# A change to a kernel

A Trainium2 kernel in raw Bass. Each change is traced through the code before it is run; then its result is given, and at the end why.

## The inputs

From the reference program:

~~~python
kernel_name = 'mk_macaron_d1_jaxref_r8_f296b4'
~~~

The reference program's inputs, by name, type and shape:

~~~text
L0_attn_x: float32 [4, 512, 128]
L0_attn_wq: float32 [128, 16, 64]
L0_attn_bq: float32 [16, 64]
L0_attn_wk: float32 [128, 16, 64]
L0_attn_bk: float32 [16, 64]
L0_attn_wv: float32 [128, 16, 64]
L0_attn_bv: float32 [16, 64]
L0_attn_wo: float32 [16, 64, 128]
L0_attn_bo: float32 [128]
L0_ffn_gate_w: float32 [128, 8]
L0_ffn_gate_b: float32 [8]
L0_ffn_w1: float32 [8, 128, 512]
L0_ffn_b1: float32 [8, 512]
L0_ffn_w2: float32 [8, 512, 128]
L0_ffn_b2: float32 [8, 128]
L0_ffn_ln_g: float32 [128]
L0_ffn_ln_b: float32 [128]
~~~

## The kernel

This version passes the check below. Parts that the changes do not touch are left out, as marked.

~~~python
from contextlib import ExitStack
import concourse.bass as bass
from concourse import mybir
ALU = mybir.AluOpType
ACT = mybir.ActivationFunctionType
F32 = mybir.dt.float32
F32R = mybir.dt.float32r
AX_X = mybir.AxisListType.X
P = 128
TILES = 16
TB = 8
BLK = TB * P
BANK = 512
E = 8
HC = 4
HP = 8
NB = 4
ST = 4
WU = 11
TEMP = 0.9
LN_EPS = 1e-5
ATT_EPS = 1e-6
FAR = -3.0e38
LAG = 2
HS = LAG + 1
FFN1, ATT, FFN2 = 0, 1, 2
def timeline():
    t = []
    unfinished = []
    def feature(*st):
        t.append(st)
        if st[0] == "K":
            t.append(("V", *st[1:]))
        finish()
        unfinished.append(("Kf" if st[0] == "K" else "Qf", *st[1:]))
    def finish():
        while unfinished:
            t.append(unfinished.pop())
    def rank(r, b, first, last):
        t.extend(("rank", r, b, i) for i in range(first, last))
    def ffn(r, first, between):
        for k in range(first, 2 * E * HC):
            b, s = divmod(k, E * HC)
            t.append(("up", r, b, s))
            t.extend(between.get((b, s), ()))
            if k >= LAG:
                t.append(("down", r, *divmod(k - LAG, E * HC)))
            t.append(("low", r, b, s))
        t.extend(("down", r, *divmod(k, E * HC)) for k in range(2 * E * HC - LAG, 2 * E * HC))
    t += [("W", 0), ("stats", FFN1, 0), ("bias",), ("norm", FFN1, 0), ("W0",), ("W", 1), ("xT", FFN1, 0, "C"),
          ("gate", FFN1, 0, "C")]
    rank(FFN1, 0, 0, 2)
    between = {(0, HC * e): [("W", e + 2)] for e in range(E)}
    between[0, 0] += [("rank", FFN1, 0, 2), ("rank", FFN1, 0, 3), ("probs", FFN1, 0)]
    between[0, 1] = [("probsT", FFN1, 0, "C")]
    between[0, 30] = [("W", 10)]
    between[0, 6] = [("stats", FFN1, 1)]
    between[0, 7] = [("norm", FFN1, 1)]
    between[0, 9] = [("xT", FFN1, 1, "C")]
    between[0, 10] = [("gate", FFN1, 1, "C")]
    for i in range(4):
        between.setdefault((0, 12 + i), []).append(("rank", FFN1, 1, i))
    between[0, 17] = [("probs", FFN1, 1)]
    between[0, 18] = [("probsT", FFN1, 1, "C")]
    between[1, 2] = [("kvbias",)]
    between[1, 4] = [("accT", FFN1, 0, "C")]
    between[1, 7] = [("addin", FFN1, 0)]
    between[1, 10] = [("stats", ATT, 0)]
    between[1, 12] = [("norm", ATT, 0)]
    between[1, 14] = [("xT", ATT, 0, "C")]
    ffn(FFN1, 0, between)
    t.append(("attention",))
    feature("K", 0, 0)
    feature("K", 0, 1)
    feature("Q", 0, 0)
    t += [("kv", 0, 0), ("accT", FFN1, 1, "A")]
# ... lines 77 to 84 left out
    t += [("kv", 0, 3), ("kvout", 0)]
    for n in range(NB - 1):
        m = n + 1
        feature("K", m, 0)
        t += [("kvT", n), ("den", n), ("denz", n, 0)]
        feature("K", m, 1)
        t += [("kv", m, 0), ("denz", n, 1), ("G", n)]
        feature("K", m, 2)
        t += [("kv", m, 1), ("z", n, 0), ("z", n, 1), ("out", n, 0)]
        feature("Q", m, 0)
        t += [("z", n, 2), ("out", n, 1)]
        feature("Q", m, 1)
        t += [("z", n, 3), ("out", n, 2)]
        feature("K", m, 3)
        feature("Q", m, 2)
        t += [("out", n, 3), ("outc", n), ("kv", m, 2)]
        if n == 0:
            t += [("stats", ATT, 1)]
        feature("Q", m, 3)
        if n == 0:
            t += [("norm", ATT, 1), ("xT", ATT, 1, "A")]
        if n == 2:
            t += [("xT", FFN2, 0, "A")]
        t += [("oT", n), ("kv", m, 3), ("kvout", m)]
        if n == 1:
            t += [("stats", FFN2, 0), ("norm", FFN2, 0)]
    n = NB - 1
    finish()
    t += [("gate", FFN2, 0, "A"), ("kvT", n), ("den", n), ("denz", n, 0), ("denz", n, 1), ("G", n)]
    rank(FFN2, 0, 0, 2)
    t += [("z", n, 0), ("z", n, 1), ("out", n, 0)]
    rank(FFN2, 0, 2, 4)
    t += [("z", n, 2), ("out", n, 1), ("probs", FFN2, 0), ("z", n, 3), ("out", n, 2), ("probsT", FFN2, 0, "A"), ("out", n, 3),
          ("outc", n), ("oT", n), ("ffn2",)]
    between = {(0, 2): [("stats", FFN2, 1)], (0, 4): [("norm", FFN2, 1)], (0, 6): [("xT", FFN2, 1, "C")],
               (0, 7): [("gate", FFN2, 1, "C")], (0, 14): [("probs", FFN2, 1)], (0, 15): [("probsT", FFN2, 1, "C")],
               (1, 4): [("accT", FFN2, 0, "C")], (1, 7): [("addin", FFN2, 0)]}
    for i in range(4):
        between[0, 10 + i] = [("rank", FFN2, 1, i)]
    ffn(FFN2, 0, between)
    t += [("accT", FFN2, 1, "C"), ("addin", FFN2, 1)]
    return t
def kernel_body(nc: bass.Bass, x_in, wq, bq, wk, bk, wv, bv, wo, bo, gate_w, gate_b,
                        w1, b1, w2, b2, ln_g, ln_b, out):
    steps = timeline()
    place, ring_use, uses, kinds = {}, {}, {"A": 0, "C": 0}, {}
    feature_use = {}
    for st in steps:
# ... lines 133 to 141 left out
            feature_use[st] = len(feature_use)
    assert set(place) == set(steps) and len(place) == len(steps)
    at = {st: i for i, st in enumerate(steps)}
    c_uses_before_attention = sum(1 for st, (r, _) in ring_use.items() if r == "C" and at[st] < at[("attention",)])
    ctx = ExitStack()
    with ctx:
        def sb(name, shape, dt=F32, scope=ctx):
            return scope.enter_context(nc.sbuf_tensor(name, shape, dt))
        def sem(name):
            return ctx.enter_context(nc.semaphore(name))
# ... lines 152 to 164 left out
        ksum = sb("ksum", [P, HP * 16])
# ... lines 166 to 190 left out
        probs = sb("probs", [P, E, TB])
# ... lines 192 to 194 left out
        hh = sb("hh", [P, HS, BLK], F32R, scope=ffn_only)
        hid = sb("hid", [P, 2, BLK], scope=ffn_only)
        hl = sb("hl", [P, HS, BLK], F32R, scope=ffn_only)
# ... lines 198 to 201 left out
        R = sb("R", [P, 2, 2 * BANK])
        X = sb("X", [P, 2, 2 * BANK])
        km = sb("km", [P, 2, 2 * BANK])
        qm = sb("qm", [P, HP, BANK])
        z2 = sb("z2", [48, BANK], F32R)
        oT = acc[:, 0, 0:BANK]
        zr = oT[0:16, :]
        psA = ctx.enter_context(nc.psum_tensor("psA", [P, 2, 2 * BANK], F32))
        psB = ctx.enter_context(nc.psum_tensor("psB", [P, 2, BANK], F32))
        psC = ctx.enter_context(nc.psum_tensor("psC", [P, 2, BANK], F32))
        table = nc.dram_tensor("gate_table", [4, E * TB, P], F32, kind="Internal").ap()
        def ps(st):
            ring, n = ring_use[st]
            return psA[:, n % 2, :] if ring == "A" else psC[:, :, :].rearrange("p a n -> p (a n)")
        def kv_ps(c):
            t = psB[:, c // 3, :] if c < 6 else psC[:, 0, :]
            return t[:, (c % 3) * (P + 1):(c % 3 + 1) * (P + 1)]
        x_loaded = [sem("x_loaded0"), sem("x_loaded1")]
        small_loaded = sem("small_loaded")
        ln_loaded = sem("ln_loaded")
        rows_loaded = sem("rows_loaded")
        att_loaded = sem("att_loaded")
# ... lines 224 to 229 left out
        w_ready = sem("w_ready")
        gw_ready = sem("gw_ready")
        cols_ready = sem("cols_ready")
        full = {"A": sem("fullA"), "C": sem("fullC")}
        b_full = sem("b_full")
        b_free = sem("b_free")
# ... lines 236 to 247 left out
        hl_ready = sem("hl_ready")
        down_done = sem("down_done")
        gated_ready = sem("gated_ready")
        acc_added = sem("acc_added")
# ... lines 252 to 255 left out
        feature_ready = sem("feature_ready")
        v_ready = sem("v_ready")
        kv_done = sem("kv_done")
        kvd_ready = sem("kvd_ready")
        kvT_ready = sem("kvT_ready")
        G_ready = sem("G_ready")
        den_full = sem("den_full")
        den_read = sem("den_read")
        z_ready = sem("z_ready")
        qz_ready = sem("qz_ready")
        out_done = sem("out_done")
# ... lines 267 to 269 left out
        def wait_full(eng, st):
            ring, n = ring_use[st]
            eng.wait_ge(full[ring], n + 1)
        def wait_left(eng, st):
            kind, a = st[0], st[1:]
            done, n = {
                "bias": (cols_ready, 1),
                "xT": (xT_ready, place[st] + 1),
                "gate": (logits_read, place[st] + 1),
                "probsT": (pT_ready, place[st] + 1),
                "up": (hid_ready, place[st] + 1),
                "accT": (acc_in_tok, place[st] + 1),
                "K": (R_ready, place[st] + 1),
                "V": (v_ready, place[st] + 1),
                "Q": (X_ready, feature_use.get(st, 0) + 1),
                "kvT": (kvT_ready, place[st] + 1),
                "G": (G_ready, place[st] + 1),
                "z": (qz_ready, place[st] + 1),
                "oT": (x_ready, x_writes.get(st, 0)),
            }[kind]
            eng.wait_ge(done, n)
        def wait_free(eng, st):
            ring, n = ring_use[st]
            slots = 2 if ring == "A" else 1
            if n >= slots:
                wait_left(eng, used_by[ring, n - slots])
        def expert_no(r, b, e):
            return (2 * (r == FFN2) + b) * E + e
        def blocks_before(r, b):
            return 2 * (r == FFN2) + b
        def x_parts(r, b):
            return {FFN1: None, ATT: ("addin", FFN1, b), FFN2: ("oT", 2 * b + 1)}[r]
        def xT_place(r, b):
            return place[next(st for st in place if st[:3] == ("xT", r, b))]
        def last_use(*kinds_blocks):
            return max(n for st, (ring, n) in ring_use.items() if ring == "A" and any(st[:len(k)] == k for k in kinds_blocks)) + 1
        x_writes = {}
        for st in steps:
# ... lines 308 to 310 left out
        for st in steps:
# ... lines 312 to 317 left out
        def _(sp):
            x_v = x_in.rearrange("n (t p) d -> p (n t) d", p=P)
            out_v = out.rearrange("n (t p) d -> p (n t) d", p=P)
            w2_v = w2.rearrange("e (c k) d -> e k c d", k=P)
            att_w = [w.rearrange("d h m -> d (h m)") for w in (wq, wk, wv)]
            sp.dma_start(x[:, 0:TB, :], x_v[:, 0:TB, :]).then_inc(x_loaded[0], 16)
            sp.dma_start(gw[:, :], gate_w).then_inc(small_loaded, 16)
            sp.dma_start(gb[:, :], gate_b.partition_broadcast(P)).then_inc(small_loaded, 16)
            sp.dma_start(rows[0:32, :], b1.rearrange("e (c k) -> (e c) k", k=P)).then_inc(rows_loaded, 16)
            sp.dma_start(rows[32:40, :], b2).then_inc(rows_loaded, 16)
            sp.dma_start(rows[40:48, :], bq.rearrange("(c j) m -> c (j m)", j=2)).then_inc(rows_loaded, 16)
            sp.dma_start(rows[48:49, :], bo.rearrange("(a d) -> a d", a=1)).then_inc(rows_loaded, 16)
            for st in steps:
                kind, a = st[0], st[1:]
                if kind == "W":
                    u, = a
                    if u >= 2:
                        sp.wait_ge(w_ready, u - 1)
                    s = stage[:, u % 2, :, :]
                    if u < E:
                        sp.dma_start(s[:, 0, :], w1[u]).then_inc(stage_loaded[u % 2], 16)
                        sp.dma_start(s[:, 1, :].rearrange("k (c d) -> k c d", c=HC), w2_v[u]).then_inc(stage_loaded[u % 2], 16)
                    else:
                        sp.dma_start(s.rearrange("p a n -> p (a n)"), att_w[u - E]).then_inc(stage_loaded[u % 2], 32)
                    if u == 1:
                        sp.dma_start(x[:, TB:TILES, :], x_v[:, TB:TILES, :]).then_inc(x_loaded[1], 16)
                        sp.dma_start(gain[:, :], ln_g.partition_broadcast(P)).then_inc(ln_loaded, 16)
                        sp.dma_start(shift[:, :], ln_b.partition_broadcast(P)).then_inc(ln_loaded, 16)
                    if u == 8:
                        sp.dma_start(wo_sb[:, :, :], wo.rearrange("(c j) m d -> (j m) c d", j=2)).then_inc(att_loaded, 16)
                elif kind == "kvbias":
                    sp.wait_ge(w_ready, WU)
                    sp.dma_start(bkv[:, 0, :], bk.rearrange("h m -> (h m)").partition_broadcast(P)).then_inc(att_loaded, 16)
                    sp.dma_start(bkv[:, 1, :], bv.rearrange("h m -> (h m)").partition_broadcast(P)).then_inc(att_loaded, 16)
                elif kind == "probsT":
                    n = place[st]
                    sp.wait_ge(pT_ready, n + 1)
                    sp.dma_start(table[n], pT[:, :]).then_inc(table_stored, 16)
                elif kind == "down" and a[2] % HC == 0:
                    r, b, s = a
                    e = s // HC
                    g = expert_no(r, b, e)
                    sp.wait_ge(table_stored, 16 * (blocks_before(r, b) + 1))
                    if g >= 2:
                        sp.wait_ge(b_free, 2 * (g - 1))
                    row = table[blocks_before(r, b), e * TB:(e + 1) * TB, :].rearrange("t p -> (t p)")
                    sp.dma_start(pb[:, g % 2, :], row.partition_broadcast(P)).then_inc(pb_loaded[g % 2], 16)
                elif kind == "ffn2":
                    sp.wait_ge(out_done, NB * HP // 2)
                elif kind == "addin" and a[0] == FFN2:
                    b = a[1]
                    sp.wait_ge(x_ready, x_writes[st])
                    sp.dma_start(out_v[:, b * TB:(b + 1) * TB, :], x[:, b * TB:(b + 1) * TB, :]).then_inc(stored, 16)
            sp.wait_ge(stored, 32)
        @block.tensor
        def _(pe):
            def split3(o, ah, al, bh, bl, start, stop):
                nc.tensor.matmul(o, ah, bh, start=start, stop=False)
                nc.tensor.matmul(o, ah, bl, start=False, stop=False)
                return nc.tensor.matmul(o, al, bh, start=False, stop=stop)
            for st in steps:
# ... lines 379 to 384 left out
                    nc.tensor.transpose(ps(st)[:, 0:49], rows[:, :], ident[0:49, 0:49]).then_inc(full["C"], 1)
# ... lines 386 to 425 left out
                elif kind == "down":
# ... lines 427 to 435 left out
                    for j in range(2):
                        cs = slice(j * BANK, (j + 1) * BANK)
                        if c == 0 and g > 0:
                            pe.wait_ge(b_free, 2 * (g - 1) + j + 1)
                        last = split3(psB[:, j, :], wh, wl, hh[:, k % HS, cs], hl[:, k % HS, cs], c == 0, c == HC - 1)
                        if c == HC - 1 and j == 0:
                            last.then_inc(b_full, 1)
                    last.then_inc(down_done, 1)
                elif kind == "accT":
                    r, b, ring = a
# ... lines 446 to 469 left out
                elif kind == "kv":
# ... lines 471 to 474 left out
                    if i == 0 and n == 0:
                        pe.wait_ge(b_free, 2 * 2 * E)
                        wait_left(pe, last_c)
                    if i == 0 and n > 0:
                        pe.wait_ge(kvd_ready, n)
                    for c in range(HP):
                        last = nc.tensor.matmul(kv_ps(c), km[:, ti % 2, c * P:(c + 1) * P], vt[:, ti % 2, c, :],
                                                start=(i == 0 and c % 3 == 0), stop=(i == ST - 1), skip_group_check=True)
                    last.then_inc(kv_done, 1)
                elif kind == "kvT":
                    n, = a
# ... lines 486 to 489 left out
                elif kind == "G":
                    n, = a
                    pe.wait_ge(kvT_ready, n + 1)
                    pe.wait_ge(att_loaded, 48)
                    for c in range(HP):
                        last = nc.tensor.matmul(ps(st)[:, c * P:(c + 1) * P], kvTs[:, c, :], wo_sb[:, c, :], start=True, stop=True)
                    last.then_inc(full["A"], 1)
                elif kind == "den":
                    n, = a
                    pe.wait_ge(kvd_ready, n + 1)
                    pe.wait_ge(feature_ready, feature_use[("Q", n, 3)] + 1)
                    if n > 0:
                        pe.wait_ge(oT_ready, n)
                    for c in range(HP):
                        last = nc.tensor.matmul(psC[0:16, 1, :], ksum[:, 16 * c:16 * (c + 1)], qm[:, c, :],
                                                start=(c == 0), stop=(c == HP - 1))
                    last.then_inc(den_full, 1)
                elif kind == "z":
                    n, j = a
# ... lines 509 to 513 left out
                elif kind == "out":
                    n, j = a
                    pe.wait_ge(qz_ready, HP // 2 * n + j + 1)
                    pe.wait_ge(G_ready, n + 1)
                    if j == 0:
                        pe.wait_ge(den_read, n + 1)
                    for c in (2 * j, 2 * j + 1):
                        last = nc.tensor.matmul(psC[:, 1, :], Gs[:, c, :], qm[:, c, :], start=(c == 0), stop=(c == HP - 1))
                    last.then_inc(out_done, 1)
                elif kind == "oT":
                    n, = a
# ... lines 525 to 529 left out
        def _(act):
            for st in steps:
# ... lines 532 to 550 left out
                elif kind == "up":
                    r, b, s = a
                    k = blocks_before(r, b) * E * HC + s
                    if k == 0:
                        act.wait_ge(cols_ready, 1)
                        act.wait_ge(consts_ready, 1)
                    wait_full(act, st)
                    if k >= HS:
                        act.wait_ge(down_done, k - HS + 1)
                    if k >= 2:
                        act.wait_ge(hl_ready, k - 1)
                    bias = cols[:, s:s + 1]
                    nc.scalar.activation(hh[:, k % HS, :], ps(st), ACT.Gelu, bias=bias)
                    nc.scalar.activation(hid[:, k % 2, :], ps(st), ACT.Gelu, bias=bias).then_inc(hid_ready, 1)
                elif kind == "accT":
                    r, b, ring = a
                    wait_full(act, st)
                    earlier = [s2 for s2 in steps[:at[st]] if s2[0] == "xT"]
                    act.wait_ge(full[ring_use[earlier[-1]][0]], ring_use[earlier[-1]][1] + 1)
                    if place[st]:
                        act.wait_ge(x_ready, x_writes[[s2 for s2 in steps[:at[st]] if s2[0] == "addin"][-1]])
                    nc.scalar.copy(tok[:, :, :].rearrange("p t d -> p (t d)"), ps(st)).then_inc(acc_in_tok, 1)
                elif kind == "attention":
                    act.wait_ge(down_done, 2 * E * HC)
                    act.wait_ge(hl_ready, 2 * E * HC)
                    act.wait_ge(acc_added, 2 * E)
                    act.wait_ge(w_ready, WU)
                elif kind == "K":
                    n, i = a
                    k = feature_use[st]
                    act.wait_ge(R_ready, ST * n + i + 1)
                    if k >= 2:
                        act.wait_ge(feature_ready, k - 1)
                    nc.scalar.activation(X[:, k % 2, :], R[:, k % 2, :], ACT.Exp)
                    nc.scalar.activation(R[:, k % 2, :], R[:, k % 2, :], ACT.Relu).then_inc(X_ready, 1)
# ... lines 586 to 596 left out
                elif kind == "kvout":
                    n, = a
                    act.wait_ge(kv_done, ST * (n + 1))
                    act.wait_ge(consts_ready, 1)
                    if n > 0:
                        act.wait_ge(den_full, n)
                    for hf in range(2):
                        ps_ = slice(64 * hf, 64 * hf + 64)
                        B3 = psB[ps_, :, 0:3 * (P + 1)].rearrange("p a (c m) -> p a c m", c=3)
# ... lines 606 to 612 left out
                elif kind == "kvT":
                    n, = a
                    wait_full(act, st)
                    nc.scalar.copy(kvTs[:, :, :].rearrange("p c m -> p (c m)"), ps(st)).then_inc(kvT_ready, 1)
                elif kind == "G":
                    n, = a
                    wait_full(act, st)
                    if n > 0:
                        act.wait_ge(out_done, HP // 2 * n)
                    nc.scalar.copy(Gs[:, :, :].rearrange("p c m -> p (c m)"), ps(st)).then_inc(G_ready, 1)
                elif kind == "outc":
                    n, = a
                    act.wait_ge(out_done, HP // 2 * (n + 1))
                    if n > 0:
                        act.wait_ge(full["A"], ring_use[("oT", n - 1)][1] + 1)
                    nc.scalar.activation(oT[:, :], psC[:, 1, :], ACT.Identity, bias=cols[:, 48:49]).then_inc(oT_ready, 1)
                elif kind == "ffn2":
                    act.wait_ge(out_done, NB * HP // 2)
                    act.wait_ge(full["A"], ring_use[("oT", NB - 1)][1] + 1)
        @block.vector
        def _(dve):
            link_count = [0]
            def link(ins):
                link_count[0] += 1
                ins.then_inc(dve_chain, 1)
                dve.wait_ge(dve_chain, link_count[0])
            def block_stats(src):
                for t in range(TB):
                    last = nc.vector.bn_stats(bst[:, t, :], src(t))
                link(last)
                for t in range(TB):
                    last = nc.vector.bn_aggr(mv[:, t, :], bst[:, t, :])
                last.then_inc(stats_ready, 1)
            def bc(v):
                return v.unsqueeze(2).to_broadcast([P, TB, E])
            for st in steps:
                kind, a = st[0], st[1:]
                if kind == "W" and a[0] == 0:
                    dve.wait_ge(small_loaded, 32)
                    link(nc.vector.tensor_copy(gwh[:, :], gw[:, :]))
                    nc.vector.tensor_tensor(gwl[:, :], gw[:, :], gwh[:, :].bitcast(F32), ALU.subtract).then_inc(gw_ready, 2)
                elif kind == "stats":
# ... lines 655 to 712 left out
                elif kind == "low":
                    r, b, s = a
                    k = blocks_before(r, b) * E * HC + s
                    dve.wait_ge(hid_ready, k + 1)
                    if k >= HS:
                        dve.wait_ge(down_done, k - HS + 1)
                    nc.vector.tensor_tensor(hl[:, k % HS, :], hid[:, k % 2, :], hh[:, k % HS, :].bitcast(F32),
                                            ALU.subtract).then_inc(hl_ready, 1)
                elif kind == "down" and a[2] % HC == HC - 1:
                    r, b, s = a
# ... lines 723 to 726 left out
                    if e == 0 and (r, b) != (FFN1, 0) and (r, b) != (FFN1, 1):
                        pr = ("accT", FFN1, b, "A" if b else "C")
                        dve.wait_ge(full[pr[3]], ring_use[pr][1] + 1)
                    if g >= 2:
                        dve.wait_ge(acc_added, g - 1)
                    for j in range(2):
                        cs = slice(j * BANK, (j + 1) * BANK)
# ... lines 734 to 745 left out
                elif kind == "addin":
# ... lines 747 to 755 left out
                    xb = x[:, b * TB:(b + 1) * TB, :]
                    dve.wait_ge(x_shifted, blocks_before(r, b) + 1)
                    nc.vector.tensor_tensor(xb, xb, tok[:, :, :], ALU.add).then_inc(x_ready, 1)
                elif kind == "attention":
                    dve.wait_ge(down_done, 2 * E * HC)
                    dve.wait_ge(acc_added, 2 * E)
                    dve.wait_ge(w_ready, WU)
                    dve.wait_ge(att_loaded, 48)
                    link(nc.vector.memset(z2[:, :].bitcast(F32), 0.0))
                elif kind == "K":
                    n, i = a
                    k = feature_use[st]
                    wait_full(dve, st)
                    if k >= 2:
                        dve.wait_ge(feature_ready, k - 1)
                    nc.vector.tensor_tensor(R[:, k % 2, :], ps(st), bkv[:, 0, :], ALU.add).then_inc(R_ready, 1)
                elif kind == "V":
                    n, i = a
# ... lines 774 to 779 left out
                elif kind in ("Kf", "Qf"):
                    n, i = a
                    k = feature_use[(kind[0], n, i)]
                    dve.wait_ge(X_ready, k + 1)
                    if kind == "Kf":
                        ti = ST * n + i
                        if ti >= 2:
                            dve.wait_ge(kv_done, ti - 1)
                        dst = km[:, ti % 2, :]
                    else:
                        if n > 0:
                            dve.wait_ge(out_done, HP // 2 * (n - 1) + i + 1)
                        dst = qm[:, 2 * i:2 * i + 2, :].rearrange("p c n -> p (c n)")
                    nc.vector.scalar_tensor_tensor(dst, X[:, k % 2, :], 1.0, R[:, k % 2, :], ALU.min, ALU.add)\
                        .then_inc(feature_ready, 1)
                elif kind == "denz":
                    n, hf = a
                    if hf == 0:
                        dve.wait_ge(den_full, n + 1)
                        if n > 0:
                            dve.wait_ge(full["A"], ring_use[("oT", n - 1)][1] + 1)
                        nc.vector.tensor_scalar(zr[:, :], psC[0:16, 1, :], ATT_EPS, None, ALU.add).then_inc(den_read, 1)
                        dve.wait_ge(den_read, n + 1)
                    cs = slice(hf * BANK // 2, (hf + 1) * BANK // 2)
                    link(nc.vector.reciprocal(zr[:, cs], zr[:, cs]))
                    if hf == 0 and n > 0:
                        dve.wait_ge(full["A"], ring_use[("z", n - 1, 3)][1] + 1)
                    link(nc.vector.tensor_copy(z2[0:16, cs], zr[:, cs]))
                    last = nc.vector.tensor_tensor(z2[32:48, cs], zr[:, cs], z2[0:16, cs].bitcast(F32), ALU.subtract)
# ... lines 809 to 815 left out
                elif kind == "oT":
                    n, = a
                    wait_full(dve, st)
                    xb = x[:, ST * n:ST * (n + 1), :]
                    nc.vector.tensor_tensor(xb, xb, ps(st)[:, 0:BANK].rearrange("p (t d) -> p t d", t=ST),
                                            ALU.add).then_inc(x_ready, 1)
                elif kind == "ffn2":
                    dve.wait_ge(out_done, NB * HP // 2)
        @block.gpsimd
        def _(pool):
            link_count = [0]
            def link(ins):
                link_count[0] += 1
                ins.then_inc(pool_chain, 1)
                pool.wait_ge(pool_chain, link_count[0])
            link(nc.gpsimd.memset(ident[:, :], 0.0))
            link(nc.gpsimd.affine_select(out=ident[:, :], in_=ident[:, :], compare_op=ALU.not_equal, fill=1.0, base=0,
                                         pattern=[[-1, P]], channel_multiplier=1))
            nc.gpsimd.memset(half[:, :], -0.5)
            link(nc.gpsimd.memset(hid[0:48, 0, :], 0.0))
            for row in (0, 32):
                v = hid[0:48, 0, :].rearrange("k (c j m) -> k c j m", c=HP, j=2)
                link(nc.gpsimd.affine_select(out=v, in_=v, compare_op=ALU.not_equal, fill=1.0, base=-row,
                                             pattern=[[-2, HP], [-1, 2], [0, P // 2]], channel_multiplier=1))
            nc.gpsimd.tensor_copy(pick[:, :, :].rearrange("k c m -> k (c m)"), hid[0:48, 0, :])
            for e in range(E):
                nc.gpsimd.memset(order[:, e:e + 1], float(E - e))
            nc.gpsimd.memset(vt[:, :, :, P:P + 1], 1.0)
            nc.gpsimd.memset(ksum[:, :], 0.0)
            nc.gpsimd.memset(kvd[:, :, :], 0.0).then_inc(consts_ready, 1)
            for st in steps:
                kind, a = st[0], st[1:]
                if kind in ("stats", "accT"):
                    n = sum(s2[0] in ("accT", "stats") for s2 in steps[:at[st]])
                    pool.wait_ge(stats_ready, n + 1)
                    link(nc.gpsimd.tensor_scalar(ve[:, :], mv[:, :, 1], LN_EPS, 1.0, ALU.add, ALU.mult))
                    nc.gpsimd.tensor_tensor(rstd[:, :], ve[:, :], half[:, :], ALU.pow).then_inc(rstd_ready, 1)
                    if kind == "stats" and st[1:] == (FFN1, 0):
                        pool.wait_ge(ln_loaded, 32)
                        link(nc.gpsimd.tensor_scalar(gain[:, :], gain[:, :], 0.5, 1.0, ALU.mult, ALU.mult))
                        link(nc.gpsimd.tensor_scalar(shift[:, :], shift[:, :], 0.5, 1.0, ALU.mult, ALU.mult))
                if kind == "W" and a[0] > 0:
                    u, = a
                    pool.wait_ge(stage_loaded[u % 2], 32 * (u // 2 + 1))
                    s = stage[:, u % 2, :, :]
                    h, l = (Wh[:, u, :, :], Wl[:, u, :, :]) if u < E else (
                        Ah[:, u - E, :].rearrange("p (a n) -> p a n", a=2), Al[:, u - E, :].rearrange("p (a n) -> p a n", a=2))
                    link(nc.gpsimd.tensor_copy(h, s))
                    if u == 1:
                        pool.wait_ge(w_ready, 1)
                    nc.gpsimd.tensor_tensor(l, s, h.bitcast(F32), ALU.subtract).then_inc(w_ready, 1)
                elif kind == "norm" and a[0] != ATT:
                    r, b = a
                    pool.wait_ge(tok_ready, tok_writes[st])
                    xb = x[:, b * TB:(b + 1) * TB, :]
                    nc.gpsimd.tensor_tensor(xb, xb, shift[:, :].unsqueeze(1).to_broadcast([P, TB, P]), ALU.add)\
                        .then_inc(x_shifted, 1)
                elif kind == "down" and a[2] % HC == HC - 1:
                    r, b, s = a
                    e = s // HC
                    g = expert_no(r, b, e)
                    pool.wait_ge(b_free, 2 * (g + 1))
                    if g:
                        pool.wait_ge(acc_added, g)
                    if e == 0:
                        pool.engine_nop().then_inc(acc_added, 1)
                    else:
                        nc.gpsimd.tensor_tensor(acc[:, b, :], acc[:, b, :], gated[:, g % 2, :], ALU.add).then_inc(acc_added, 1)
_INS = ['L0_attn_x', 'L0_attn_wq', 'L0_attn_bq', 'L0_attn_wk', 'L0_attn_bk', 'L0_attn_wv', 'L0_attn_bv', 'L0_attn_wo',
        'L0_attn_bo', 'L0_ffn_gate_w', 'L0_ffn_gate_b', 'L0_ffn_w1', 'L0_ffn_b1', 'L0_ffn_w2', 'L0_ffn_b2',
        'L0_ffn_ln_g', 'L0_ffn_ln_b']
_OUTS = [((4, 512, 128), 'float32')]
def kernel(**inputs):
# ... lines 889 to 894 left out
    for name in _INS:
        a = _np.ascontiguousarray(inputs[name])
        arrays[f"in_{name}_dram"] = a
        args.append(nc.dram_tensor(f"in_{name}_dram", a.shape, _mybir.dt.from_np(a.dtype), kind="ExternalInput").ap())
    for i, (shape, dtype) in enumerate(_OUTS):
        dt = _mybir.dt.from_np(_np.dtype(dtype))
        args.append(nc.dram_tensor(f"out_{i}_dram", shape, dt, kind="ExternalOutput").ap())
# ... lines 902 to 906 left out
~~~

## The check

Each version is built for the chip and then run in the instruction-level simulator with its race detector on. The run must end, and the outputs must be finite and agree with the reference within bounds. A version can fail by a data race, a semaphore race, a deadlock, NaN or inf, wrong values, a read of memory that it has not written, or a refusal by the build. The simulator fills memory that was never written with NaN and refuses most reads of bytes that still belong to an earlier tile.

## Change 1, to the kernel above

~~~diff
--- before.py
+++ after.py
@@ -38,7 +38,7 @@
             t.append(unfinished.pop())
     def rank(r, b, first, last):
         t.extend(("rank", r, b, i) for i in range(first, last))
-    def ffn(r, first, between):
+    def ffn(r, between, first=0):
         for k in range(first, 2 * E * HC):
             b, s = divmod(k, E * HC)
             t.append(("up", r, b, s))
@@ -46,8 +46,7 @@
             if k >= LAG:
                 t.append(("down", r, *divmod(k - LAG, E * HC)))
             t.append(("low", r, b, s))
-        t.extend(("down", r, *divmod(k, E * HC)) for k in range(2 * E * HC - LAG, 2 * E * HC))
-    t += [("W", 0), ("stats", FFN1, 0), ("bias",), ("norm", FFN1, 0), ("W0",), ("W", 1), ("xT", FFN1, 0, "C"),
+    t += [("W", 0), ("stats", FFN1, 0), ("norm", FFN1, 0), ("xT", FFN1, 0, "C"), ("W0",), ("W", 1), ("bias",),
           ("gate", FFN1, 0, "C")]
     rank(FFN1, 0, 0, 2)
     between = {(0, HC * e): [("W", e + 2)] for e in range(E)}
@@ -57,20 +56,21 @@
     between[0, 6] = [("stats", FFN1, 1)]
     between[0, 7] = [("norm", FFN1, 1)]
     between[0, 9] = [("xT", FFN1, 1, "C")]
-    between[0, 10] = [("gate", FFN1, 1, "C")]
+    between[0, 11] = [("gate", FFN1, 1, "C")]
     for i in range(4):
         between.setdefault((0, 12 + i), []).append(("rank", FFN1, 1, i))
     between[0, 17] = [("probs", FFN1, 1)]
-    between[0, 18] = [("probsT", FFN1, 1, "C")]
+    between[0, 19] = [("probsT", FFN1, 1, "C")]
     between[1, 2] = [("kvbias",)]
     between[1, 4] = [("accT", FFN1, 0, "C")]
     between[1, 7] = [("addin", FFN1, 0)]
     between[1, 10] = [("stats", ATT, 0)]
     between[1, 12] = [("norm", ATT, 0)]
     between[1, 14] = [("xT", ATT, 0, "C")]
-    ffn(FFN1, 0, between)
-    t.append(("attention",))
-    feature("K", 0, 0)
+    ffn(FFN1, between)
+    b_last = E * HC - 1
+    t += [("K", 0, 0), ("down", FFN1, 1, b_last - 1), ("V", 0, 0), ("down", FFN1, 1, b_last)]
+    unfinished.append(("Kf", 0, 0))
     feature("K", 0, 1)
     feature("Q", 0, 0)
     t += [("kv", 0, 0), ("accT", FFN1, 1, "A")]
@@ -85,24 +85,29 @@
     t += [("kv", 0, 3), ("kvout", 0)]
     for n in range(NB - 1):
         m = n + 1
+        finish()
         feature("K", m, 0)
-        t += [("kvT", n), ("den", n), ("denz", n, 0)]
+        t += [("kvT", n)]
+        finish()
+        t += [("den", n, 0), ("denz", n, 0), ("den", n, 1), ("kv", m, 0), ("denz", n, 1)]
         feature("K", m, 1)
-        t += [("kv", m, 0), ("denz", n, 1), ("G", n)]
+        t += [("G", n), ("z", n, 0)]
         feature("K", m, 2)
-        t += [("kv", m, 1), ("z", n, 0), ("z", n, 1), ("out", n, 0)]
+        t += [("out", n, 0), ("z", n, 1), ("kv", m, 1)]
         feature("Q", m, 0)
-        t += [("z", n, 2), ("out", n, 1)]
+        t += [("out", n, 1), ("z", n, 2)]
         feature("Q", m, 1)
-        t += [("z", n, 3), ("out", n, 2)]
+        t += [("out", n, 2), ("z", n, 3)]
+        feature("Q", m, 2)
+        if n == 0:
+            t += [("stats", ATT, 1)]
         feature("K", m, 3)
-        feature("Q", m, 2)
         t += [("out", n, 3), ("outc", n), ("kv", m, 2)]
         if n == 0:
-            t += [("stats", ATT, 1)]
+            t += [("norm", ATT, 1)]
         feature("Q", m, 3)
         if n == 0:
-            t += [("norm", ATT, 1), ("xT", ATT, 1, "A")]
+            t += [("xT", ATT, 1, "A")]
         if n == 2:
             t += [("xT", FFN2, 0, "A")]
         t += [("oT", n), ("kv", m, 3), ("kvout", m)]
@@ -110,19 +115,20 @@
             t += [("stats", FFN2, 0), ("norm", FFN2, 0)]
     n = NB - 1
     finish()
-    t += [("gate", FFN2, 0, "A"), ("kvT", n), ("den", n), ("denz", n, 0), ("denz", n, 1), ("G", n)]
+    t += [("gate", FFN2, 0, "A"), ("den", n, 0)]
     rank(FFN2, 0, 0, 2)
-    t += [("z", n, 0), ("z", n, 1), ("out", n, 0)]
+    t += [("denz", n, 0), ("den", n, 1)]
     rank(FFN2, 0, 2, 4)
-    t += [("z", n, 2), ("out", n, 1), ("probs", FFN2, 0), ("z", n, 3), ("out", n, 2), ("probsT", FFN2, 0, "A"), ("out", n, 3),
-          ("outc", n), ("oT", n), ("ffn2",)]
-    between = {(0, 2): [("stats", FFN2, 1)], (0, 4): [("norm", FFN2, 1)], (0, 6): [("xT", FFN2, 1, "C")],
-               (0, 7): [("gate", FFN2, 1, "C")], (0, 14): [("probs", FFN2, 1)], (0, 15): [("probsT", FFN2, 1, "C")],
+    t += [("probs", FFN2, 0), ("denz", n, 1), ("kvT", n), ("G", n), ("probsT", FFN2, 0, "A"), ("up", FFN2, 0, 0),
+          ("z", n, 0), ("z", n, 1), ("low", FFN2, 0, 0), ("out", n, 0), ("z", n, 2), ("out", n, 1), ("z", n, 3),
+          ("up", FFN2, 0, 1), ("out", n, 2), ("out", n, 3), ("low", FFN2, 0, 1), ("outc", n)]
+    between = {(0, 2): [("oT", n)], (0, 4): [("stats", FFN2, 1)], (0, 6): [("norm", FFN2, 1)], (0, 8): [("xT", FFN2, 1, "C")],
+               (0, 10): [("gate", FFN2, 1, "C")], (0, 16): [("probs", FFN2, 1)], (0, 18): [("probsT", FFN2, 1, "C")],
                (1, 4): [("accT", FFN2, 0, "C")], (1, 7): [("addin", FFN2, 0)]}
     for i in range(4):
-        between[0, 10 + i] = [("rank", FFN2, 1, i)]
-    ffn(FFN2, 0, between)
-    t += [("accT", FFN2, 1, "C"), ("addin", FFN2, 1)]
+        between[0, 12 + i] = [("rank", FFN2, 1, i)]
+    ffn(FFN2, between, LAG)
+    t += [("down", FFN2, 1, b_last - 1), ("down", FFN2, 1, b_last), ("accT", FFN2, 1, "C"), ("addin", FFN2, 1)]
     return t
 def kernel_body(nc: bass.Bass, x_in, wq, bq, wk, bk, wv, bv, wo, bo, gate_w, gate_b,
                         w1, b1, w2, b2, ln_g, ln_b, out):
@@ -142,7 +148,7 @@
             feature_use[st] = len(feature_use)
     assert set(place) == set(steps) and len(place) == len(steps)
     at = {st: i for i, st in enumerate(steps)}
-    c_uses_before_attention = sum(1 for st, (r, _) in ring_use.items() if r == "C" and at[st] < at[("attention",)])
+    c_uses_before_attention = sum(1 for st, (r, _) in ring_use.items() if r == "C" and at[st] < at[("K", 0, 0)])
     ctx = ExitStack()
     with ctx:
         def sb(name, shape, dt=F32, scope=ctx):
@@ -216,6 +222,8 @@
         def kv_ps(c):
             t = psB[:, c // 3, :] if c < 6 else psC[:, 0, :]
             return t[:, (c % 3) * (P + 1):(c % 3 + 1) * (P + 1)]
+        def den_ps(hf):
+            return psC[0:16, hf, 0:BANK // 2]
         x_loaded = [sem("x_loaded0"), sem("x_loaded1")]
         small_loaded = sem("small_loaded")
         ln_loaded = sem("ln_loaded")
@@ -358,12 +366,12 @@
                     e = s // HC
                     g = expert_no(r, b, e)
                     sp.wait_ge(table_stored, 16 * (blocks_before(r, b) + 1))
+                    if (r, b, e) == (FFN2, 0, 0):
+                        sp.wait_ge(out_done, NB * HP // 2)
                     if g >= 2:
                         sp.wait_ge(b_free, 2 * (g - 1))
                     row = table[blocks_before(r, b), e * TB:(e + 1) * TB, :].rearrange("t p -> (t p)")
                     sp.dma_start(pb[:, g % 2, :], row.partition_broadcast(P)).then_inc(pb_loaded[g % 2], 16)
-                elif kind == "ffn2":
-                    sp.wait_ge(out_done, NB * HP // 2)
                 elif kind == "addin" and a[0] == FFN2:
                     b = a[1]
                     sp.wait_ge(x_ready, x_writes[st])
@@ -477,6 +485,7 @@
                         wait_left(pe, last_c)
                     if i == 0 and n > 0:
                         pe.wait_ge(kvd_ready, n)
+                        pe.wait_ge(den_read, 2 * n - 1)
                     for c in range(HP):
                         last = nc.tensor.matmul(kv_ps(c), km[:, ti % 2, c * P:(c + 1) * P], vt[:, ti % 2, c, :],
                                                 start=(i == 0 and c % 3 == 0), stop=(i == ST - 1), skip_group_check=True)
@@ -495,13 +504,14 @@
                         last = nc.tensor.matmul(ps(st)[:, c * P:(c + 1) * P], kvTs[:, c, :], wo_sb[:, c, :], start=True, stop=True)
                     last.then_inc(full["A"], 1)
                 elif kind == "den":
-                    n, = a
+                    n, hf = a
                     pe.wait_ge(kvd_ready, n + 1)
                     pe.wait_ge(feature_ready, feature_use[("Q", n, 3)] + 1)
-                    if n > 0:
+                    if hf == 1 and n > 0:
                         pe.wait_ge(oT_ready, n)
                     for c in range(HP):
-                        last = nc.tensor.matmul(psC[0:16, 1, :], ksum[:, 16 * c:16 * (c + 1)], qm[:, c, :],
+                        last = nc.tensor.matmul(den_ps(hf), ksum[:, 16 * c:16 * (c + 1)],
+                                                qm[:, c, hf * BANK // 2:(hf + 1) * BANK // 2],
                                                 start=(c == 0), stop=(c == HP - 1))
                     last.then_inc(den_full, 1)
                 elif kind == "z":
@@ -516,7 +526,7 @@
                     pe.wait_ge(qz_ready, HP // 2 * n + j + 1)
                     pe.wait_ge(G_ready, n + 1)
                     if j == 0:
-                        pe.wait_ge(den_read, n + 1)
+                        pe.wait_ge(den_read, 2 * (n + 1))
                     for c in (2 * j, 2 * j + 1):
                         last = nc.tensor.matmul(psC[:, 1, :], Gs[:, c, :], qm[:, c, :], start=(c == 0), stop=(c == HP - 1))
                     last.then_inc(out_done, 1)
@@ -554,6 +564,9 @@
                     if k == 0:
                         act.wait_ge(cols_ready, 1)
                         act.wait_ge(consts_ready, 1)
+                    if r == FFN2 and b == 0 and s == 0:
+                        act.wait_ge(feature_ready, len(feature_use))
+                        act.wait_ge(kv_done, NB * ST)
                     wait_full(act, st)
                     if k >= HS:
                         act.wait_ge(down_done, k - HS + 1)
@@ -570,15 +583,13 @@
                     if place[st]:
                         act.wait_ge(x_ready, x_writes[[s2 for s2 in steps[:at[st]] if s2[0] == "addin"][-1]])
                     nc.scalar.copy(tok[:, :, :].rearrange("p t d -> p (t d)"), ps(st)).then_inc(acc_in_tok, 1)
-                elif kind == "attention":
-                    act.wait_ge(down_done, 2 * E * HC)
-                    act.wait_ge(hl_ready, 2 * E * HC)
-                    act.wait_ge(acc_added, 2 * E)
-                    act.wait_ge(w_ready, WU)
                 elif kind == "K":
                     n, i = a
                     k = feature_use[st]
                     act.wait_ge(R_ready, ST * n + i + 1)
+                    if k == 0:
+                        act.wait_ge(down_done, 2 * E * HC)
+                        act.wait_ge(hl_ready, 2 * E * HC)
                     if k >= 2:
                         act.wait_ge(feature_ready, k - 1)
                     nc.scalar.activation(X[:, k % 2, :], R[:, k % 2, :], ACT.Exp)
@@ -599,7 +610,8 @@
                     act.wait_ge(kv_done, ST * (n + 1))
                     act.wait_ge(consts_ready, 1)
                     if n > 0:
-                        act.wait_ge(den_full, n)
+                        act.wait_ge(den_full, 2 * n)
+                        act.wait_ge(kvT_ready, n)
                     for hf in range(2):
                         ps_ = slice(64 * hf, 64 * hf + 64)
                         B3 = psB[ps_, :, 0:3 * (P + 1)].rearrange("p a (c m) -> p a c m", c=3)
@@ -613,6 +625,8 @@
                 elif kind == "kvT":
                     n, = a
                     wait_full(act, st)
+                    if n == 0:
+                        act.wait_ge(b_free, 2 * 2 * E)
                     nc.scalar.copy(kvTs[:, :, :].rearrange("p c m -> p (c m)"), ps(st)).then_inc(kvT_ready, 1)
                 elif kind == "G":
                     n, = a
@@ -626,9 +640,6 @@
                     if n > 0:
                         act.wait_ge(full["A"], ring_use[("oT", n - 1)][1] + 1)
                     nc.scalar.activation(oT[:, :], psC[:, 1, :], ACT.Identity, bias=cols[:, 48:49]).then_inc(oT_ready, 1)
-                elif kind == "ffn2":
-                    act.wait_ge(out_done, NB * HP // 2)
-                    act.wait_ge(full["A"], ring_use[("oT", NB - 1)][1] + 1)
         @block.vector
         def _(dve):
             link_count = [0]
@@ -648,6 +659,7 @@
             for st in steps:
                 kind, a = st[0], st[1:]
                 if kind == "W" and a[0] == 0:
+                    nc.vector.memset(z2[:, :].bitcast(F32), 0.0)
                     dve.wait_ge(small_loaded, 32)
                     link(nc.vector.tensor_copy(gwh[:, :], gw[:, :]))
                     nc.vector.tensor_tensor(gwl[:, :], gw[:, :], gwh[:, :].bitcast(F32), ALU.subtract).then_inc(gw_ready, 2)
@@ -716,6 +728,10 @@
                     dve.wait_ge(hid_ready, k + 1)
                     if k >= HS:
                         dve.wait_ge(down_done, k - HS + 1)
+                    if r == FFN2 and b == 0 and s < HS:
+                        dve.wait_ge(kv_done, NB * ST)
+                        if s:
+                            dve.wait_ge(out_done, (NB - 1) * HP // 2 + s)
                     nc.vector.tensor_tensor(hl[:, k % HS, :], hid[:, k % 2, :], hh[:, k % HS, :].bitcast(F32),
                                             ALU.subtract).then_inc(hl_ready, 1)
                 elif kind == "down" and a[2] % HC == HC - 1:
@@ -727,6 +743,8 @@
                     if e == 0 and (r, b) != (FFN1, 0) and (r, b) != (FFN1, 1):
                         pr = ("accT", FFN1, b, "A" if b else "C")
                         dve.wait_ge(full[pr[3]], ring_use[pr][1] + 1)
+                    if (r, b, e) == (FFN2, 0, 0):
+                        dve.wait_ge(out_done, NB * HP // 2)
                     if g >= 2:
                         dve.wait_ge(acc_added, g - 1)
                     for j in range(2):
@@ -756,16 +774,13 @@
                     xb = x[:, b * TB:(b + 1) * TB, :]
                     dve.wait_ge(x_shifted, blocks_before(r, b) + 1)
                     nc.vector.tensor_tensor(xb, xb, tok[:, :, :], ALU.add).then_inc(x_ready, 1)
-                elif kind == "attention":
-                    dve.wait_ge(down_done, 2 * E * HC)
-                    dve.wait_ge(acc_added, 2 * E)
-                    dve.wait_ge(w_ready, WU)
-                    dve.wait_ge(att_loaded, 48)
-                    link(nc.vector.memset(z2[:, :].bitcast(F32), 0.0))
                 elif kind == "K":
                     n, i = a
                     k = feature_use[st]
                     wait_full(dve, st)
+                    if k == 0:
+                        dve.wait_ge(down_done, 2 * E * HC)
+                        dve.wait_ge(att_loaded, 48)
                     if k >= 2:
                         dve.wait_ge(feature_ready, k - 1)
                     nc.vector.tensor_tensor(R[:, k % 2, :], ps(st), bkv[:, 0, :], ALU.add).then_inc(R_ready, 1)
@@ -783,10 +798,14 @@
                     dve.wait_ge(X_ready, k + 1)
                     if kind == "Kf":
                         ti = ST * n + i
+                        if ti == 0:
+                            dve.wait_ge(hl_ready, 2 * E * HC)
                         if ti >= 2:
                             dve.wait_ge(kv_done, ti - 1)
                         dst = km[:, ti % 2, :]
                     else:
+                        if n == 0 and i == 0:
+                            dve.wait_ge(acc_added, 2 * E)
                         if n > 0:
                             dve.wait_ge(out_done, HP // 2 * (n - 1) + i + 1)
                         dst = qm[:, 2 * i:2 * i + 2, :].rearrange("p c n -> p (c n)")
@@ -794,13 +813,12 @@
                         .then_inc(feature_ready, 1)
                 elif kind == "denz":
                     n, hf = a
-                    if hf == 0:
-                        dve.wait_ge(den_full, n + 1)
-                        if n > 0:
-                            dve.wait_ge(full["A"], ring_use[("oT", n - 1)][1] + 1)
-                        nc.vector.tensor_scalar(zr[:, :], psC[0:16, 1, :], ATT_EPS, None, ALU.add).then_inc(den_read, 1)
-                        dve.wait_ge(den_read, n + 1)
+                    if hf == 0 and n > 0:
+                        dve.wait_ge(full["A"], ring_use[("oT", n - 1)][1] + 1)
+                    dve.wait_ge(den_full, 2 * n + hf + 1)
                     cs = slice(hf * BANK // 2, (hf + 1) * BANK // 2)
+                    nc.vector.tensor_scalar(zr[:, cs], den_ps(hf), ATT_EPS, None, ALU.add).then_inc(den_read, 1)
+                    dve.wait_ge(den_read, 2 * n + hf + 1)
                     link(nc.vector.reciprocal(zr[:, cs], zr[:, cs]))
                     if hf == 0 and n > 0:
                         dve.wait_ge(full["A"], ring_use[("z", n - 1, 3)][1] + 1)
@@ -819,8 +837,6 @@
                     xb = x[:, ST * n:ST * (n + 1), :]
                     nc.vector.tensor_tensor(xb, xb, ps(st)[:, 0:BANK].rearrange("p (t d) -> p t d", t=ST),
                                             ALU.add).then_inc(x_ready, 1)
-                elif kind == "ffn2":
-                    dve.wait_ge(out_done, NB * HP // 2)
         @block.gpsimd
         def _(pool):
             link_count = [0]
~~~

### Trace

1. The diff, in order:
 - `ffn` takes `first` last and loses its tail of downs; `xT` moves ahead of `W0` and `bias`; some `between` places shift.
 - The FFN1 tail becomes K(0,0), down 30, V(0,0), down 31, and `attention` disappears.
 - The attention loop is reordered; `den` becomes two halves. At n=3, up/low 0 and 1 of FFN2 interleave with z/out, and oT(3) moves to (0,2).
 - `den_ps(hf)` is `psC[0:16, hf, 0:256]`, in banks 0 and 1.
 - SP, ACT and DVE lose `attention`/`ffn2` waits and gain local ones (`out_done`, `feature_ready`, `kv_done`, `hl_ready`, `b_free`).
 - The z2 memset moves to W 0. The `den_read` and `den_full` counts double.

2. Startup. Does `xT` use `ident` before it exists, now that the bias transpose no longer precedes it? The PE lines for xT are left out. Pool links both `ident` writes through `pool_chain` before it raises `rstd_ready`, and the first normalisation needs rstd before tok can be transposed. The identity is therefore complete by data dependence. `bias` is now C use 1 and waits for `xT_ready`; gate waits for `cols_ready`. Both come from earlier steps.

3. The scoped SBUF map. From the start of hh, hh is 0–12 KiB, hid 12–20, hl 20–32, with lines 198–201 left out. R is 8 KiB, X 8, km 8, qm 16, z2 2. The new low waits fit R starting where hh starts: hl[0] at 20–24 is km[1] (`kv_done`), hl[1] at 24–28 is qm[0:2] (`out_done` 13), and hl[2] at 28–32 is qm[2:4] (`out_done` 14).

4. K(0,0) inside the FFN1 tail. Can DVE's `dve.wait_ge(down_done, 2 * E * HC)` block PE? It needs 64, raised by PE's down 31. PE goes K, down 30, V, down 31. K and V reuse slots freed by up 30 and up 31 (`hid_ready`), and c is 2 then 3, so no `b_free` wait applies. PE reaches 64 without DVE's K. R[0] then covers hh bytes whose readers have finished. ACT waits for 64 downs and 64 lows before X covers hh[2] and hid[0]. Kf(0,0) writes hid[1]'s bytes after `hl_ready` 64. Gated is still written by down 31, ahead of Qf(0,0), which waits `acc_added` 16. No cycle and no overlap here.

5. The lost `w_ready` wait. `kvbias` on SP waits `w_ready` 11 before the two bkv transfers, and `att_loaded` 48 needs both. DVE's first K waits 48, so it inherits `w_ready`. ACT's K follows `R_ready`, which inherits it too. PE's own weight wait for K is in left-out lines.

6. z2 memset at W 0. Could FFN1 traffic overwrite it, or could an early DMA race it? z2 sits at 40–42 on the map of step 3. Lines 198–201 decide whether a scoped tensor reaches there. The new kvT wait `b_free` 32 points to kvTs sharing bytes with pb, since `b_free` marks pb read; that would leave gated as the tensor at 32–40 and z2 past the scope. Even if gated or pb reached z2, rows 16–31 would hold finite data, and `pick` is zero there: the two selects put ones only at rows 0–15 and 32–47. Rows 0:16 and 32:48 are rewritten by denz. The value survives both layouts, unless the simulator refuses rows 16–31 as bytes of an earlier tile; the printed waits do not suggest an early stage overlap. Left with a small doubt.

7. den in psC bank 0. kv chunks 6 and 7 live there too. den(n,0) waits `kvd_ready` n+1, so kvout has read them. kv(m,0) waits `den_read` 2m-1: 1 for m=1, 3 for m=2, 5 for m=3. DVE reaches those after denz(0,0), (1,0), (2,0). PE order is den 0, den 1, kv(m,0), and of these three denz(n,0) needs only den 0 (`den_full` 2n+1), so no cycle forms. Accumulation bits: the Trainium skill's PSUM page says a first matmul clears the whole bank on the written quadrants. Chunk 6 starts and clears all of bank 0, chunk 7 then overwrites, and no den group is open by then.

8. den in bank 1. For n>0, half 1 waits `oT_ready` n, so outc has read the bank. For n=0, kv(0,0) waited for the last C user. out(n,0) waits `den_read` 2(n+1) = 2, 4, 6, 8. DVE may read bank 0 while PE writes bank 1, which is no shared bank. Each denz writes zr, increments `den_read` and waits for exactly that count before the reciprocal, closing the same-engine read-after-write.

9. ksum and kvd. kvout(n) waits `den_full` 2n (2, 4, 6), both halves of the previous den, and `kvT_ready` n. Both old readers are finished.

10. Loop order for qm, km and vt. Qf(m,i) needs `out_done` 4n+i+1. Qf(m,0) follows out 0; Qf(m,1) is flushed after out 1; Qf(m,2) is flushed with K(m,3), after out 2; Qf(m,3) follows out 3. z(n,3) precedes Q(m,2). km/vt: K(m,2) needs kv(m,0), K(m,3) needs kv(m,1), both earlier. `unfinished` never holds two, so `feature_ready` order matches `feature_use`.

11. The FFN2 head. up(0,0) waits `feature_ready` 32 and `kv_done` 16 before hh/hid cover R, X and km. low 1 waits 13 and its step follows out(3,0); low 2 waits 14. Ring A runs probsT, up 0, z0, z1, z2, z3, up 1: z2 needs z0's `qz_ready`, up 1 needs z2's, both earlier DVE work. SP's pb load waits `out_done` 16, so Gs, kvTs and qm are done with. DVE's first gated write waits 16.

12. oT(3) at (0,2). oT aliases acc[:,0]; the first FFN2 evacuation of acc[:,0] is down 3, issued at k=5, and DVE's oT step has waited for that transpose. The C-ring xT at (0,8) follows oT on PE, which needed outc's read of psC. stats(FFN2,1) at (0,4) follows the final x update.

13. Weighing. The riskiest new access is den's half in psC bank 0 beside the kv sums, closed by `pe.wait_ge(den_read, 2 * n - 1)` and `kvd_ready`. Remaining doubt lies in the left-out placement of z2's neighbours and PE's K waits. No printed line gives a failure, so a pass is forecast.

Verdict before the run: it passes the check (chance of passing: 77 in 100).

### Result

The version failed with a data race.

~~~text
RaceCondition: Single-core race (core 0)
WRITE(hl) without proper synchronization with prior op READ(qm) which is PE instruction #1539, but this WRITE is only synchronized with PE instructions through #1538.
Prior Instruction I-2141 :  PE Matmult wait:S[den_read]>=8 out=[dt.float32@psC_set+512:[[1024, 128], [1, 512]]] in=[dt.float32@qm_set:[[4096, 128], [1, 512]], dt.float32@Gs_set:[[1024, 128], [1, 128]]] start_tensor_calc=True stop_tensor_calc=False tile_size=(128, 128) tile_position=(0, 0) 
Current Instruction I-4998 : DVE TensorTensor wait:S[kv_done]>=16 out=[dt.float32r@hl_set+1024:[[3072, 128], [1, 1024]]] in=[dt.float32@hid_set:[[2048, 128], [1, 1024]], dt.float32@hh_set+1024:[[3072, 128], [1, 1024]]] op=AluOpType.subtract  update:S[hl_ready]++1
~~~

## Trying a fix

The writer is the DVE subtract of `low` for FFN2: `hl_set+1024` is `hl[1]`, and `hid[0]` plus `hh[1]` give k = 64, so s = 0. The unsynchronized reader, PE #1539, is the first matmul of `out(3,0)`, on `qm[0]`, with `den_read` at 8.

`blocks_before` is 2, so k is 64, 65, 66 and the slots `k % HS` are 1, 2, 0. The added `if s:` and `+ s` take s for the slot: s = 0 gets no `out_done` wait, s = 1 gets 13, s = 2 gets 14. With the likely overlay, `hl[1]` covers `qm[0:2]` and needs 13, `hl[2]` covers `qm[2:4]` and needs 14, while `hl[0]` covers `km[1]`, for which `kv_done` suffices. Indexing both lines by slot mends s = 0 and the same slip at s = 1.

~~~diff
--- before.py
+++ after.py
@@ -731,6 +731,6 @@
                     if r == FFN2 and b == 0 and s < HS:
                         dve.wait_ge(kv_done, NB * ST)
-                        if s:
-                            dve.wait_ge(out_done, (NB - 1) * HP // 2 + s)
+                        if k % HS:
+                            dve.wait_ge(out_done, (NB - 1) * HP // 2 + k % HS)
                     nc.vector.tensor_tensor(hl[:, k % HS, :], hid[:, k % 2, :], hh[:, k % HS, :].bitcast(F32),
                                             ALU.subtract).then_inc(hl_ready, 1)
~~~

Low 0 now waits for `out_done` 13 and low 1 for 14, after the last PE reads of their bytes. `out(3,0)` needs only the earlier DVE steps z0 and z1, and `out(3,1)` needs z2, which precedes low 1, so no wait cycle appears. A second race later in FFN2, around `gated`, `pb` or the left-out placements, could still be hidden, but the printed `out_done` 16 waits cover the likely ones. Chance of passing: 85 in 100.

The patched version passed the check.

The pass confirms slot-based waits here; nothing ran on a chip. The patch cures the fault: low 0 gives up running ahead of `out(3,0)`, and the needless `out_done` wait at s = 2 goes. The message itself shows `hl[1]` over `qm[0]`; the rest of the overlay rests on left-out lines. The forecast errs: `out(3,0)` also waits `den_read` 8 from denz and `G_ready`, and its `qz_ready` count is 13, DVE's z0 alone, so DVE's z1 is not needed; for `out(3,1)`, `HP // 2 * n + j + 1` is 14, DVE's z0 and z1, so DVE's z2 is not needed. All of these come before the low that waits, so the conclusion that no cycle appears stands.

## Why change 1 failed

The code sets the rule: a write by one engine into aliased bytes must be ordered after another engine's earlier reads of those bytes, by its own wait or by an earlier one. Before the change, DVE's `ffn2` step, with `dve.wait_ge(out_done, NB * HP // 2)`, stood ahead of each FFN2 low. The Trainium skill's architecture page, "The Big Picture", calls unsynchronised access by independent engines a real hazard, so a chip could compute wrong attention output.

The trace in hindsight. Step 3 went wrong, and step 11 built on it without checking: "The new low waits fit" gives hl[0], hl[1] and hl[2] to the first three FFN2 lows. The message bears out the byte map for `hl[1]` over `qm[0]`, but s was taken as the slot. Putting s = 0 into the printed `k = blocks_before(r, b) * E * HC + s` would have exposed it.

While the `ffn2` wait covered the whole phase, the slot did not matter. Step 11 listed the narrower waits but did not compare each with the slot really written; the patched version ties the count to `k % HS`. Step 13's "No printed line gives a failure" is therefore false, and its doubt was placed in left-out lines instead.

To carry over. When one wait for a whole phase is replaced by waits per ring slot over aliased memory, evaluate the ring index with the running counter at the phase's first trips. A count that is no multiple of the ring depth, here 64 with depth 3, shifts every slot against waits written in terms of s.
